# A change to a kernel

A Trainium2 kernel in raw Bass. Each change is traced through the code before it is run; then its result is given, and at the end why.

## The inputs

From the reference program:

~~~python
kernel_name = 'mk_adj_resnorm_d1_adj_r2_04b736'
_drawn_inputs = setup_inputs
def setup_inputs(seed: int=0):
    np.random.seed(seed)
    _w = jnp.asarray
    def _rec_inputs():
        import jax
        import jax.numpy as jnp
        _gk = jax.random.key(seed)
        x = 7.22e-05 + 1 * jax.random.normal(jax.random.fold_in(_gk, 1), (16, 512, 256), jnp.float32)
        _w = (1.0 + jnp.arange(512, dtype=jnp.float32)) ** (-0.5)
        _w = _w / _w.mean()
        _pij = jnp.clip(0.00390625 * _w[:, None] * _w[None, :], 0.0, 1.0)
        _a = jax.random.uniform(jax.random.fold_in(_gk, 2), (512, 512)) < _pij
        _a = jnp.logical_or(_a, jnp.swapaxes(_a, -1, -2))
        _a = jnp.logical_or(_a, jnp.eye(512, dtype=bool))
        _af = _a.astype(jnp.float32)
        _af = _af * jax.random.uniform(jax.random.fold_in(_gk, 3), (512, 512), jnp.float32, 0.05, 0.00390622)
        adj = _af
        return (x, adj)
    x, adj = _rec_inputs()
    def _L0_gnn_setup():
        import jax, jax.numpy as jnp
        import numpy as np
        B, N, D, T = (64, 128, 256, 3)
        def _lin(v, W, b):
            return jnp.einsum('...i,oi->...o', v, W) + b
        key = jax.random.key(seed)
        ks = jax.random.split(key, 12)
        s2 = 1.0 / np.sqrt(2 * D)
        s1 = 1.0 / np.sqrt(D)
        return {'x': jax.random.normal(ks[0], (B, N, D), jnp.float32), 'in_mat': jax.random.uniform(ks[1], (N, N), jnp.float32) / N, 'out_mat': jax.random.uniform(ks[2], (N, N), jnp.float32) / N, 'w3_w': jax.random.normal(ks[3], (D, 2 * D), jnp.float32) * s2, 'w3_b': jnp.zeros((D,), jnp.float32), 'u3_w': jax.random.normal(ks[4], (D, D), jnp.float32) * s1, 'u3_b': jnp.zeros((D,), jnp.float32), 'w4_w': jax.random.normal(ks[5], (D, 2 * D), jnp.float32) * s2, 'w4_b': jnp.zeros((D,), jnp.float32), 'w5_w': jax.random.normal(ks[6], (D, 2 * D), jnp.float32) * s2, 'w5_b': jnp.zeros((D,), jnp.float32), 'u5_w': jax.random.normal(ks[7], (D, D), jnp.float32) * s1, 'u5_b': jnp.zeros((D,), jnp.float32)}
    _L0_gnn_all = _L0_gnn_setup()
    _L0_gnn_in = {k: v for k, v in _L0_gnn_all.items() if k in ('w3_w', 'w3_b', 'u3_w', 'u3_b', 'w4_w', 'w4_b', 'w5_w', 'w5_b', 'u5_w', 'u5_b')}
    del _L0_gnn_all
    return {'x': x, 'adj': adj, 'L0_gnn_w3_w': _L0_gnn_in['w3_w'], 'L0_gnn_w3_b': _L0_gnn_in['w3_b'], 'L0_gnn_u3_w': _L0_gnn_in['u3_w'], 'L0_gnn_u3_b': _L0_gnn_in['u3_b'], 'L0_gnn_w4_w': _L0_gnn_in['w4_w'], 'L0_gnn_w4_b': _L0_gnn_in['w4_b'], 'L0_gnn_w5_w': _L0_gnn_in['w5_w'], 'L0_gnn_w5_b': _L0_gnn_in['w5_b'], 'L0_gnn_u5_w': _L0_gnn_in['u5_w'], 'L0_gnn_u5_b': _L0_gnn_in['u5_b']}
def setup_inputs(seed=0):
    import zlib
    import numpy as np
    out = dict(_drawn_inputs(seed))
    spreads = {'L0_gnn_w3_b': (0.0, 0.462),
     'L0_gnn_u3_b': (0.0, 0.409),
     'L0_gnn_w4_b': (0.0, 0.8),
     'L0_gnn_w5_b': (0.0, 0.1),
     'L0_gnn_u5_b': (0.0, 0.1)}
    factors = {'L0_gnn_w3_w': 3.969, 'L0_gnn_w4_w': 8.0}
    for name, (base, spread) in spreads.items():
        noise = np.random.default_rng([zlib.crc32(name.encode()), seed]).standard_normal(out[name].shape)
        drawn = base * np.exp(spread * noise) if base else spread * noise
        out[name] = jnp.asarray(drawn.astype(out[name].dtype))
    for name, factor in factors.items():
        out[name] = (out[name] * factor).astype(out[name].dtype)
    return out
~~~

## The kernel

This version passes the check below.

~~~python
from contextlib import ExitStack
import concourse.bass as bass
from concourse import mybir
def gated_graph_steps_kernel(nc: bass.Bass, x, adj, w3_w, w3_b, u3_w, u3_b, w4_w, w4_b,
                             w5_w, w5_b, u5_w, u5_b, out):
    F32 = mybir.dt.float32
    F32R = mybir.dt.float32r
    ALU = mybir.AluOpType
    ACT = mybir.ActivationFunctionType
    P = 128
    B, N, D = x.shape
    STEPS = 3
    SLOTS = 2
    PAIRS = B // SLOTS
    UNITS = STEPS * SLOTS
    NT = N // P
    DT = D // P
    HALVES = 2
    EPS = 1e-5
    LAST_STEP = UNITS - SLOTS
    QUAD = 32
    QUADS = P // QUAD
    MOVES = QUADS
    assert NT == QUADS and DT == HALVES and N == 512 and PAIRS >= 3
    def half(p, k, j):
        return 2 * UNITS * p + (2 * k + j + 1)
    def part(p, s, j):
        return 2 * SLOTS * p + (2 * s + j + 1)
    def once(p, s):
        return SLOTS * p + (s + 1)
    def summed(p, s, t):
        return SLOTS * NT * (p + 1) + (NT * s + t + 1)
    def stored(p):
        return 16 * (p + 1)
    def moved(p, k):
        return 16 * MOVES * STEPS * p + 16 * MOVES * (k // SLOTS + 1)
    def x_moved(p):
        return 16 * MOVES * (p + 1)
    ctx = ExitStack()
    with ctx:
        def sb(name, shape, dt=F32):
            return ctx.enter_context(nc.sbuf_tensor(name, shape, dt))
        def sem(name):
            return ctx.enter_context(nc.semaphore(name))
        adjT_hi = sb("adjT_hi", [P, NT, N], F32R)
        adjT_lo = sb("adjT_lo", [P, NT, N], F32R)
        WEIGHTS = ("u3", "w4", "w3", "w5", "u5")
        wT_hi = {w: sb(f"{w}T_hi", [P, DT, D], F32R) for w in WEIGHTS}
        wT_lo = {w: sb(f"{w}T_lo", [P, DT, D], F32R) for w in WEIGHTS}
        BIASES = ("w3", "w4", "w5", "u3", "u5")
        bias_in = sb("bias_in", [P, len(BIASES), DT])
        bias = sb("bias", [P, 3, DT])
        ident = sb("ident", [P, P])
        minus_half = sb("minus_half", [P, NT])
        table_scratch = sb("table_scratch", [P, 1])
        x_in = [sb(f"x_in{s}", [P, NT, D]) for s in range(SLOTS)]
        x_mixed = [sb(f"x_mixed{s}", [P, NT, D]) for s in range(SLOTS)]
        x_res = [sb(f"x_res{s}", [P, NT, D]) for s in range(SLOTS)]
        x_blocks = [sb(f"x_blocks{s}", [P, NT * D]) for s in range(SLOTS)]
        h_blocks = [sb(f"h_blocks{s}", [P, NT * D]) for s in range(SLOTS)]
        nat = [sb(f"nat{s}", [P, NT * D]) for s in range(SLOTS)]
        nat_hi = [sb(f"nat_hi{s}", [P, NT * D], F32R) for s in range(SLOTS)]
        nat_lo = [sb(f"nat_lo{s}", [P, NT * D], F32R) for s in range(SLOTS)]
        hT = [sb(f"hT{s}", [P, DT, N]) for s in range(SLOTS)]
        hT_hi = [sb(f"hT_hi{s}", [P, DT, N], F32R) for s in range(SLOTS)]
        hT_lo = [sb(f"hT_lo{s}", [P, DT, N], F32R) for s in range(SLOTS)]
        y = [sb(f"y{s}", [P, NT, D]) for s in range(SLOTS)]
        stats = [sb(f"stats{s}", [P, NT, 6]) for s in range(SLOTS)]
        moments = [sb(f"moments{s}", [P, NT, 2]) for s in range(SLOTS)]
        var_eps = [sb(f"var_eps{s}", [P, NT]) for s in range(SLOTS)]
        rstd = [sb(f"rstd{s}", [P, NT]) for s in range(SLOTS)]
        aT_hi = sb("aT_hi", [P, DT, N], F32R)
        aT_lo = sb("aT_lo", [P, DT, N], F32R)
        u_sb = sb("u_sb", [P, DT, N])
        r_sb = sb("r_sb", [P, DT, N])
        z_sb = sb("z_sb", [P, DT, N])
        v_sb = sb("v_sb", [P, DT, N])
        rh = sb("rh", [P, DT, N])
        rh_hi = sb("rh_hi", [P, DT, N], F32R)
        rh_lo = sb("rh_lo", [P, DT, N], F32R)
        change = sb("change", [P, DT, N])
        adj_in = sb("adj_in", [P, NT, N])
        w_in = {"w3": v_sb, "w4": r_sb, "w5": z_sb,
                "u3": change[:, 0, :].rearrange("p (t d) -> p t d", t=DT),
                "u5": change[:, 1, :].rearrange("p (t d) -> p t d", t=DT)}
        w_sum = {"w4": rh[:, 0, :].rearrange("p (t d) -> p t d", t=DT),
                 "w3": rh[:, 1, :].rearrange("p (t d) -> p t d", t=DT),
                 "w5": u_sb[:, 0, :].rearrange("p (t d) -> p t d", t=DT)}
        w_nat = {**w_sum, "u3": w_in["u3"], "u5": w_in["u5"]}
        banks = [ctx.enter_context(nc.psum_tensor(f"bank{i}", [P, N], F32)) for i in range(8)]
        u_bank, ra_bank, z_bank, v_bank = banks[0:2], banks[2:4], banks[4:6], banks[6:8]
        PREP = [("adj", 0, 4), ("adj", 1, 5), ("adj", 2, 6), ("adj", 3, 7),
                ("u3", 0, 4), ("w4", 0, 5), ("w3", 0, 6), ("w5", 0, 7), ("u5", 0, 0)]
        x_loaded = [sem(f"x_loaded{s}") for s in range(SLOTS)]
        x_mixed_loaded = [sem(f"x_mixed_loaded{s}") for s in range(SLOTS)]
        x_kept = [sem(f"x_kept{s}") for s in range(SLOTS)]
        hT_moved = [sem(f"hT_moved{s}") for s in range(SLOTS)]
        nat_moved = [sem(f"nat_moved{s}") for s in range(SLOTS)]
        y_stored = [sem(f"y_stored{s}") for s in range(SLOTS)]
        adj_loaded = sem("adj_loaded")
        w_loaded = {w: sem(f"{w}_loaded") for w in WEIGHTS}
        bias_loaded = sem("bias_loaded")
        prep_done = sem("prep_done")
        u_done = sem("u_done")
        r_done = sem("r_done")
        z_done = sem("z_done")
        v_done = sem("v_done")
        a_done = sem("a_done")
        prep_hi = sem("prep_hi")
        u_copied = sem("u_copied")
        r_ready = sem("r_ready")
        z_ready = sem("z_ready")
        v_ready = sem("v_ready")
        rh_hi_ready = sem("rh_hi_ready")
        h_hi_ready = sem("h_hi_ready")
        nat_hi_ready = sem("nat_hi_ready")
        a_hi_ready = sem("a_hi_ready")
        w_added = sem("w_added")
        prep_lo = sem("prep_lo")
        bias_ready = sem("bias_ready")
        r_summed = sem("r_summed")
        z_summed = sem("z_summed")
        rh_ready = sem("rh_ready")
        rh_lo_ready = sem("rh_lo_ready")
        diff_ready = sem("diff_ready")
        change_ready = sem("change_ready")
        h_ready = sem("h_ready")
        h_blocks_ready = sem("h_blocks_ready")
        x_blocks_ready = sem("x_blocks_ready")
        h_lo_ready = sem("h_lo_ready")
        nat_lo_ready = sem("nat_lo_ready")
        a_lo_ready = sem("a_lo_ready")
        y_summed = sem("y_summed")
        moments_ready = sem("moments_ready")
        var_ready = sem("var_ready")
        y_ready = sem("y_ready")
        scratch_ready = sem("scratch_ready")
        ident_zero = sem("ident_zero")
        ident_ready = sem("ident_ready")
        exponent_ready = sem("exponent_ready")
        rstd_ready = sem("rstd_ready")
        x_rows = x.rearrange("b (t p) d -> b p t d", p=P)
        x_mixed_rows = x.rearrange("b (p t) d -> b p t d", p=P)
        out_rows = out.rearrange("b (t p) d -> b p t d", p=P)
        HALF = NT * D // HALVES
        def flat_half(t, j):
            return t[:, j * HALF:(j + 1) * HALF]
        def by_quads(t, j):
            return t[:, :].rearrange("p (c a i) -> p a c i", a=QUADS, i=QUAD)[:, 2 * j:2 * j + 2]
        def nat_half(t, j):
            return t[:, :].rearrange("p (a c i) -> p a c i", a=QUADS, i=QUAD)[:, 2 * j:2 * j + 2]
        def flat(t):
            return t[:, :, :].rearrange("p t d -> p (t d)")
        block = ctx.enter_context(nc.Block())
        @block.sync
        def _(sp):
            def move_h(p, k):
                s = k % SLOTS
                sp.wait_ge(h_blocks_ready, half(p, k, 1))
                for a in range(QUADS):
                    sp.dma_start(nat[s][:, a * D:(a + 1) * D],
                                 h_blocks[s][a * QUAD:(a + 1) * QUAD, :].rearrange("j (b x) -> j b x", b=QUADS)
                                 ).then_inc(nat_moved[s], 16)
            def move_x(p, s):
                sp.wait_ge(x_blocks_ready, part(p, s, 1))
                for q in range(QUADS):
                    sp.dma_start(hT[s][:, :, q * P:(q + 1) * P],
                                 x_blocks[s][q * QUAD:(q + 1) * QUAD, :].rearrange("i (a d n) -> i a d n",
                                                                                  a=QUADS, d=DT)
                                 ).then_inc(hT_moved[s], 16)
            def load_x(b, s):
                sp.dma_start(x_in[s][:, :, :], x_rows[b]).then_inc(x_loaded[s], 16)
                sp.dma_start(x_mixed[s][:, :, :], x_mixed_rows[b]).then_inc(x_mixed_loaded[s], 16)
            load_x(0, 0)
            sp.dma_start(adj_in[:, :, :], adj.rearrange("(t p) m -> p t m", p=P)).then_inc(adj_loaded, 16)
            load_x(1, 1)
            for w, src in (("w3", w3_w), ("w5", w5_w)):
                sp.dma_start(w_in[w][:, :, :], src.rearrange("(t p) i -> p t i", p=P)).then_inc(w_loaded[w], 16)
            for s in range(SLOTS):
                move_x(0, s)
            def pair(p, last):
                sp.wait_ge(y_summed, summed(p - 1, 1, NT - 1))
                for s in range(SLOTS):
                    sp.dma_start(x_res[s][:, :, :], x_in[s][:, :, :]).then_inc(x_kept[s], 16)
                if not last:
                    sp.wait_ge(x_kept[0], 16 * p + 16)
                    sp.wait_ge(x_kept[1], 16 * p + 16)
                    sp.wait_ge(nat_lo_ready, half(p, 1, 1))
                    sp.wait_ge(x_blocks_ready, part(p, 1, 1))
                    for s in range(SLOTS):
                        load_x(SLOTS * p + (SLOTS + s), s)
                for k in range(UNITS):
                    move_h(p, k)
                    if k >= LAST_STEP and not last:
                        move_x(p + 1, k % SLOTS)
                for s in range(SLOTS):
                    sp.wait_ge(y_ready, once(p, s))
                    sp.dma_start(out_rows[SLOTS * p + s], y[s][:, :, :]).then_inc(y_stored[s], 16)
            with sp.Fori(0, PAIRS - 1) as p:
                pair(p, False)
            pair(PAIRS - 1, True)
            for s in range(SLOTS):
                sp.wait_ge(y_stored[s], stored(PAIRS))
        @block.gpsimd
        def _(pool):
            nc.gpsimd.memset(table_scratch[:, :], 0.0).then_inc(scratch_ready, 1)
            pool.sem_inc(y_summed, SLOTS * NT)
            for s in range(SLOTS):
                pool.sem_inc(y_stored[s], 16)
            nc.gpsimd.memset(ident[:, :], 0.0).then_inc(ident_zero, 1)
            pool.wait_ge(ident_zero, 1)
            nc.gpsimd.affine_select(out=ident[:, :], in_=ident[:, :], compare_op=ALU.not_equal, fill=1.0, base=0,
                                    pattern=[[-1, P]], channel_multiplier=1).then_inc(ident_ready, 1)
            for i, src in enumerate((w3_b, w4_b, w5_b, u3_b, u5_b)):
                pool.dma_start(bias_in[:, i, :], src.rearrange("(t p) -> p t", p=P),
                               allow_slow_non_contiguous=True).then_inc(bias_loaded, 16)
            nc.gpsimd.memset(minus_half[:, :], -0.5).then_inc(exponent_ready, 1)
            pool.wait_ge(exponent_ready, 1)
            def pair(p):
                for s in range(SLOTS):
                    pool.wait_ge(var_ready, once(p, s))
                    nc.gpsimd.tensor_tensor(rstd[s][:, :], var_eps[s][:, :], minus_half[:, :],
                                            ALU.pow).then_inc(rstd_ready, 1)
            with pool.Fori(0, PAIRS) as p:
                pair(p)
        @block.tensor
        def _(pe):
            def product(bank, w_hi, w_lo, m_hi, m_lo, first, last):
                nc.tensor.matmul(bank[:, :], w_hi, m_hi, start=first, stop=False)
                nc.tensor.matmul(bank[:, :], w_hi, m_lo, start=False, stop=False)
                return nc.tensor.matmul(bank[:, :], w_lo, m_hi, start=False, stop=last)
            def weigh(bank, w, j, m_hi, m_lo, first=True, last=True):
                for d in range(DT):
                    cols = slice(j * P, (j + 1) * P)
                    done = product(bank, wT_hi[w][:, d, cols], wT_lo[w][:, d, cols], m_hi[:, d, :], m_lo[:, d, :],
                                   first and d == 0, last and d == DT - 1)
                return done
            def adjacency(p, k, j, first=False):
                s = k % SLOTS
                if not first:
                    pe.wait_ge(r_ready, half(p, k - 1, j))
                for t in range(NT):
                    if j == 0 and t == 0:
                        pe.wait_ge(nat_lo_ready, half(p, k, 1))
                    if j == 0 and first:
                        pe.wait_ge(prep_lo, t + 1)
                    hi, lo = (n[s][:, t * D + j * P:t * D + (j + 1) * P] for n in (nat_hi, nat_lo))
                    done = product(ra_bank[j], hi, lo, adjT_hi[:, t, :], adjT_lo[:, t, :], t == 0, t == NT - 1)
                done.then_inc(a_done, 1)
            def prepare(q):
                what, i, bank = PREP[q]
                if what == "adj":
                    tiles = [adj_in[:, t, i * P:(i + 1) * P] for t in range(NT)]
                else:
                    tiles = [w_nat[what][:, t, d * P:(d + 1) * P] for d in range(DT) for t in range(DT)]
                for n, tile in enumerate(tiles):
                    done = nc.tensor.transpose(banks[bank][:, n * P:(n + 1) * P], tile, ident[:, :])
                done.then_inc(prep_done, 1)
            pe.wait_ge(ident_ready, 1)
            pe.wait_ge(adj_loaded, 16)
            for q in range(4):
                prepare(q)
            adjacency(0, 0, 0, first=True)
            for q in range(4, len(PREP)):
                if PREP[q][0] in w_sum:
                    pe.wait_ge(w_added, 1 + list(w_sum).index(PREP[q][0]))
                else:
                    pe.wait_ge(w_loaded[PREP[q][0]], 16)
                prepare(q)
            adjacency(0, 0, 1, first=True)
            pe.wait_ge(prep_lo, len(PREP))
            def pair(p, last):
                for k in range(UNITS):
                    s = k % SLOTS
                    pe.wait_ge(h_lo_ready, half(p, k, 1))
                    for j in range(HALVES):
                        weigh(u_bank[j], "u3", j, hT_hi[s], hT_lo[s]).then_inc(u_done, 1)
                    pe.wait_ge(a_lo_ready, half(p, k, 1))
                    for j in range(HALVES):
                        weigh(ra_bank[j], "w4", j, aT_hi, aT_lo).then_inc(r_done, 1)
                    if k > 0:
                        pe.wait_ge(z_ready, half(p, k - 1, 1))
                    for j in range(HALVES):
                        weigh(z_bank[j], "w3", j, aT_hi, aT_lo).then_inc(z_done, 1)
                    if k > 0:
                        pe.wait_ge(v_ready, half(p, k - 1, 1))
                    for j in range(HALVES):
                        weigh(v_bank[j], "w5", j, aT_hi, aT_lo, last=False)
                    pe.wait_ge(rh_lo_ready, half(p, k, 1))
                    for j in range(HALVES):
                        weigh(v_bank[j], "u5", j, rh_hi, rh_lo, first=False).then_inc(v_done, 1)
                    if k < UNITS - 1 or not last:
                        for j in range(HALVES):
                            adjacency(p, k + 1, j)
                if not last:
                    pe.wait_ge(z_ready, half(p, UNITS - 1, 1))
                    pe.wait_ge(v_ready, half(p, UNITS - 1, 1))
            with pe.Fori(0, PAIRS - 1) as p:
                pair(p, False)
            pair(PAIRS - 1, True)
        @block.scalar
        def _(act):
            for w, src in (("u3", u3_w), ("w4", w4_w), ("u5", u5_w)):
                act.dma_start(w_in[w][:, :, :], src.rearrange("(t p) i -> p t i", p=P)).then_inc(w_loaded[w], 16)
            def state_hi(p, k, s, j):
                nc.scalar.copy(hT_hi[s][:, j, :], hT[s][:, j, :]).then_inc(h_hi_ready, 1)
            def x_state_hi(p, s):
                act.wait_ge(hT_moved[s], x_moved(p))
                for j in range(HALVES):
                    state_hi(p, s, s, j)
            def new_rows(p, s):
                act.wait_ge(x_loaded[s], 16 * p + 16)
                for j in range(HALVES):
                    nc.scalar.copy(flat_half(nat_hi[s], j), flat_half(flat(x_in[s]), j)).then_inc(nat_hi_ready, 1)
            def a_high(p, k, j):
                act.wait_ge(a_done, half(p, k, j))
                nc.scalar.copy(aT_hi[:, j, :], ra_bank[j][:, :]).then_inc(a_hi_ready, 1)
            def load_table():
                nc.scalar.activation(table_scratch[:, :], table_scratch[:, :], ACT.Sigmoid)
            act.wait_ge(scratch_ready, 1)
            load_table()
            new_rows(0, 0)
            for q, (what, i, bank) in enumerate(PREP):
                if q == 4:
                    x_state_hi(0, 0)
                    a_high(0, 0, 0)
                act.wait_ge(prep_done, q + 1)
                dst = adjT_hi[:, i, :] if what == "adj" else flat(wT_hi[what])
                nc.scalar.copy(dst, banks[bank][:, :]).then_inc(prep_hi, 1)
            a_high(0, 0, 1)
            new_rows(0, 1)
            act.wait_ge(bias_ready, 3)
            act.wait_ge(prep_lo, len(PREP))
            def pair(p, last):
                def candidate(k):
                    for j in range(HALVES):
                        act.wait_ge(v_done, half(p, k, j))
                        nc.scalar.activation(v_sb[:, j, :], v_bank[j][:, :], ACT.Tanh,
                                             bias=bias[:, 2, j:j + 1]).then_inc(v_ready, 1)
                for k in range(UNITS):
                    s = k % SLOTS
                    for j in range(HALVES):
                        act.wait_ge(u_done, half(p, k, j))
                        nc.scalar.copy(u_sb[:, j, :], u_bank[j][:, :]).then_inc(u_copied, 1)
                    if 0 < k <= LAST_STEP:
                        for j in range(HALVES):
                            act.wait_ge(h_ready, half(p, k - 1, j))
                            state_hi(p, k + 1, 1 - s, j)
                    for j in range(HALVES):
                        act.wait_ge(r_summed, half(p, k, j))
                        nc.scalar.activation(r_sb[:, j, :], ra_bank[j][:, :], ACT.Sigmoid,
                                             bias=bias[:, 1, j:j + 1]).then_inc(r_ready, 1)
                    for j in range(HALVES):
                        act.wait_ge(rh_ready, half(p, k, j))
                        nc.scalar.copy(rh_hi[:, j, :], rh[:, j, :]).then_inc(rh_hi_ready, 1)
                    for j in range(HALVES):
                        act.wait_ge(z_summed, half(p, k, j))
                        nc.scalar.activation(z_sb[:, j, :], z_bank[j][:, :], ACT.Sigmoid,
                                             bias=bias[:, 0, j:j + 1]).then_inc(z_ready, 1)
                    if 0 < k <= LAST_STEP:
                        act.wait_ge(nat_moved[1 - s], moved(p, k - 1))
                        for j in range(HALVES):
                            nc.scalar.copy(by_quads(nat_hi[1 - s], j),
                                           nat_half(nat[1 - s], j)).then_inc(nat_hi_ready, 1)
                    if k == 0:
                        x_state_hi(p, 1)
                    if k >= LAST_STEP and not last:
                        new_rows(p + 1, k % SLOTS)
                    if k == UNITS - 1 and not last:
                        x_state_hi(p + 1, 0)
                    candidate(k)
                    if k < UNITS - 1 or not last:
                        for j in range(HALVES):
                            a_high(p, k + 1, j)
            with act.Fori(0, PAIRS - 1) as p:
                load_table()
                pair(p, False)
            pair(PAIRS - 1, True)
        @block.vector
        def _(dve):
            def new_rows_low(p, s):
                for j in range(HALVES):
                    dve.wait_ge(nat_hi_ready, half(p, s, j))
                    nc.vector.tensor_tensor(flat_half(nat_lo[s], j), flat_half(flat(x_in[s]), j),
                                            flat_half(nat_hi[s], j), ALU.subtract).then_inc(nat_lo_ready, 1)
            def transpose_x(p, s):
                dve.wait_ge(x_mixed_loaded[s], 16 * p + 16)
                for d in range(DT):
                    nc.vector.transpose(
                        x_blocks[s][:, :].rearrange("p (a d r t) -> p d a t r", a=QUADS, d=DT, t=NT)[:, d],
                        x_mixed[s][:, :, :].rearrange("p t (d i a) -> p d a t i", d=DT, a=QUADS)[:, d],
                    ).then_inc(x_blocks_ready, 1)
            def state_low(p, k, s):
                for j in range(HALVES):
                    dve.wait_ge(h_hi_ready, half(p, k, j))
                    nc.vector.tensor_tensor(hT_lo[s][:, j, :], hT[s][:, j, :], hT_hi[s][:, j, :],
                                            ALU.subtract).then_inc(h_lo_ready, 1)
            def a_low(p, k, j):
                dve.wait_ge(a_hi_ready, half(p, k, j))
                nc.vector.tensor_tensor(aT_lo[:, j, :], ra_bank[j][:, :], aT_hi[:, j, :],
                                        ALU.subtract).then_inc(a_lo_ready, 1)
            def prepare_low(q):
                what, i, bank = PREP[q]
                hi, lo = (adjT_hi[:, i, :], adjT_lo[:, i, :]) if what == "adj" else \
                    (flat(wT_hi[what]), flat(wT_lo[what]))
                dve.wait_ge(prep_hi, q + 1)
                nc.vector.tensor_tensor(lo, banks[bank][:, :], hi, ALU.subtract).then_inc(prep_lo, 1)
            transpose_x(0, 0)
            new_rows_low(0, 0)
            for q in range(4):
                prepare_low(q)
            for w, total in w_sum.items():
                dve.wait_ge(w_loaded[w], 16)
                nc.vector.tensor_tensor(total, w_in[w][:, :, 0:D], w_in[w][:, :, D:2 * D],
                                        ALU.add).then_inc(w_added, 1)
            transpose_x(0, 1)
            dve.wait_ge(bias_loaded, 16 * len(BIASES))
            for i, (a, b) in enumerate((("w3", "u3"), ("w4", "u3"), ("w5", "u5"))):
                nc.vector.tensor_tensor(bias[:, i, :], bias_in[:, BIASES.index(a), :],
                                        bias_in[:, BIASES.index(b), :], ALU.add).then_inc(bias_ready, 1)
            a_low(0, 0, 0)
            for q in range(4, len(PREP)):
                prepare_low(q)
            state_low(0, 0, 0)
            a_low(0, 0, 1)
            new_rows_low(0, 1)
            def pair(p, first, last):
                def update(k):
                    s = k % SLOTS
                    def diff(j):
                        dve.wait_ge(v_ready, half(p, k, j))
                        nc.vector.tensor_tensor(change[:, j, :], v_sb[:, j, :], hT[s][:, j, :],
                                                ALU.subtract).then_inc(diff_ready, 1)
                    def gate(j):
                        dve.wait_ge(diff_ready, half(p, k, j))
                        dve.wait_ge(z_ready, half(p, k, j))
                        nc.vector.tensor_tensor(change[:, j, :], z_sb[:, j, :], change[:, j, :],
                                                ALU.mult).then_inc(change_ready, 1)
                    def add(j):
                        dve.wait_ge(change_ready, half(p, k, j))
                        nc.vector.tensor_tensor(hT[s][:, j, :], hT[s][:, j, :], change[:, j, :],
                                                ALU.add).then_inc(h_ready, 1)
                    def blocks(j):
                        dve.wait_ge(h_ready, half(p, k, j))
                        nc.vector.transpose(
                            h_blocks[s][:, :].rearrange("p (b t d i) -> p d b t i", b=QUADS, t=NT, d=DT)[:, j],
                            hT[s][:, j, :].rearrange("p (t j b) -> p b t j", t=NT, b=QUADS),
                        ).then_inc(h_blocks_ready, 1)
                    diff(0)
                    gate(0)
                    diff(1)
                    add(0)
                    gate(1)
                    blocks(0)
                    add(1)
                    blocks(1)
                def residual(p, s):
                    dve.wait_ge(y_stored[s], stored(p))
                    dve.wait_ge(x_kept[s], 16 * p + 16)
                    dve.wait_ge(nat_moved[s], moved(p, LAST_STEP + s))
                    h_rows = nat[s][:, :].rearrange("p (a t d i) -> p t d a i", a=QUADS, t=NT, d=DT)
                    for t in range(NT):
                        x_row, y_row = (n[s][:, t, :].rearrange("p (d a i) -> p d a i", d=DT, a=QUADS)
                                        for n in (x_res, y))
                        nc.vector.tensor_tensor(y_row, h_rows[:, t], x_row, ALU.add).then_inc(y_summed, 1)
                def statistics(p, s):
                    for t in range(NT):
                        dve.wait_ge(y_summed, summed(p, s, t))
                        nc.vector.bn_stats(stats[s][:, t, :], y[s][:, t, :])
                    dve.drain()
                    for t in range(NT):
                        done = nc.vector.bn_aggr(moments[s][:, t, :], stats[s][:, t, :])
                    done.then_inc(moments_ready, 1)
                    dve.wait_ge(moments_ready, once(p, s))
                    nc.vector.tensor_scalar(var_eps[s][:, :], moments[s][:, :, 1], EPS, None,
                                            ALU.add).then_inc(var_ready, 1)
                def normalise(p, s):
                    dve.wait_ge(rstd_ready, once(p, s))
                    for t in range(NT):
                        done = nc.vector.tensor_scalar(y[s][:, t, :], y[s][:, t, :], moments[s][:, t, 0:1],
                                                       rstd[s][:, t:t + 1], ALU.subtract, ALU.mult)
                    done.then_inc(y_ready, 1)
                for k in range(UNITS):
                    s = k % SLOTS
                    if k == UNITS - 1:
                        finish = (p, 0)
                    elif k == 0 and not first:
                        finish = (p - 1, 1)
                    else:
                        finish = None
                    for j in range(HALVES):
                        dve.wait_ge(r_done, half(p, k, j))
                        dve.wait_ge(u_copied, half(p, k, j))
                        nc.vector.tensor_tensor(ra_bank[j][:, :], ra_bank[j][:, :], u_sb[:, j, :],
                                                ALU.add).then_inc(r_summed, 1)
                    for j in range(HALVES):
                        dve.wait_ge(r_ready, half(p, k, j))
                        nc.vector.tensor_tensor(rh[:, j, :], r_sb[:, j, :], hT[s][:, j, :],
                                                ALU.mult).then_inc(rh_ready, 1)
                    for j in range(HALVES):
                        dve.wait_ge(rh_hi_ready, half(p, k, j))
                        nc.vector.tensor_tensor(rh_lo[:, j, :], rh[:, j, :], rh_hi[:, j, :],
                                                ALU.subtract).then_inc(rh_lo_ready, 1)
                    for j in range(HALVES):
                        dve.wait_ge(z_done, half(p, k, j))
                        nc.vector.tensor_tensor(z_bank[j][:, :], z_bank[j][:, :], u_sb[:, j, :],
                                                ALU.add).then_inc(z_summed, 1)
                    if 0 < k <= LAST_STEP:
                        state_low(p, k + 1, 1 - s)
                        for j in range(HALVES):
                            dve.wait_ge(nat_hi_ready, half(p, k + 1, j))
                            nc.vector.tensor_tensor(by_quads(nat_lo[1 - s], j), nat_half(nat[1 - s], j),
                                                    by_quads(nat_hi[1 - s], j),
                                                    ALU.subtract).then_inc(nat_lo_ready, 1)
                    if finish:
                        residual(*finish)
                        statistics(*finish)
                    if k == 0:
                        state_low(p, 1, 1)
                    if k in (2, 3) and not last:
                        transpose_x(p + 1, k - 2)
                    if k >= LAST_STEP and not last:
                        new_rows_low(p + 1, k % SLOTS)
                    if k == UNITS - 1 and not last:
                        state_low(p, UNITS, 0)
                    if finish:
                        normalise(*finish)
                    update(k)
                    if k < UNITS - 1 or not last:
                        for j in range(HALVES):
                            a_low(p, k + 1, j)
                if last:
                    residual(p, 1)
                    statistics(p, 1)
                    normalise(p, 1)
            pair(0, True, False)
            with dve.Fori(1, PAIRS - 1) as p:
                pair(p, False, False)
            pair(PAIRS - 1, False, True)
_INS = ['x', 'adj', 'L0_gnn_w3_w', 'L0_gnn_w3_b', 'L0_gnn_u3_w', 'L0_gnn_u3_b', 'L0_gnn_w4_w', 'L0_gnn_w4_b',
        'L0_gnn_w5_w', 'L0_gnn_w5_b', 'L0_gnn_u5_w', 'L0_gnn_u5_b']
_OUTS = [((16, 512, 256), 'float32')]
def kernel(**inputs):
    import numpy as _np
    import concourse.bacc as _bacc
    from concourse import mybir as _mybir
    from concourse.bass_utils import run_bass_kernel_spmd as _run
    nc = _bacc.Bacc("TRN2", target_bir_lowering=False, num_devices=1)
    arrays, args = {}, []
    for name in _INS:
        a = _np.ascontiguousarray(inputs[name])
        arrays[f"in_{name}_dram"] = a
        args.append(nc.dram_tensor(f"in_{name}_dram", a.shape, _mybir.dt.from_np(a.dtype), kind="ExternalInput").ap())
    for i, (shape, dtype) in enumerate(_OUTS):
        dt = _mybir.dt.from_np(_np.dtype(dtype))
        args.append(nc.dram_tensor(f"out_{i}_dram", shape, dt, kind="ExternalOutput").ap())
    gated_graph_steps_kernel(nc, *args)
    r = _run(nc, [arrays], core_ids=[0])
    return r.results[0]["out_0_dram"]
~~~

## The check

Each version is built for the chip and then run in the instruction-level simulator with its race detector on. The run must end, and the outputs must be finite and agree with the reference within bounds. A version can fail by a data race, a semaphore race, a deadlock, NaN or inf, wrong values, a read of memory that it has not written, or a refusal by the build. The simulator fills memory that was never written with NaN and refuses most reads of bytes that still belong to an earlier tile. The race detector takes semaphore waits and drains, with what follows from them, as order. Queue order serves between TensorE's matmuls and transposes, except in the row-tile case below; on another engine it does not order a compute instruction's write after an earlier compute instruction's read, whatever the distance. It also counts as data races, when nothing orders them, two engines on one PSUM bank and 32-partition quadrant, reads included; two matmuls from different row tiles of one tiling mode into one bank and quadrant; and two Pool instructions in which different Q7 cores both read or both write the same 16 partitions, the cores being counted from each operand's start partition. A wait on an engine's compute instruction covers its earlier compute instructions. Most reads of SBUF or PSUM bytes last written under another tensor's name are refused, padding included.

## Change 1, to the kernel above

~~~diff
--- before.py
+++ after.py
@@ -168,16 +168,13 @@
                                  x_blocks[s][q * QUAD:(q + 1) * QUAD, :].rearrange("i (a d n) -> i a d n",
                                                                                   a=QUADS, d=DT)
                                  ).then_inc(hT_moved[s], 16)
-            def load_x(b, s):
-                sp.dma_start(x_in[s][:, :, :], x_rows[b]).then_inc(x_loaded[s], 16)
-                sp.dma_start(x_mixed[s][:, :, :], x_mixed_rows[b]).then_inc(x_mixed_loaded[s], 16)
-            load_x(0, 0)
             sp.dma_start(adj_in[:, :, :], adj.rearrange("(t p) m -> p t m", p=P)).then_inc(adj_loaded, 16)
-            load_x(1, 1)
-            for w, src in (("w3", w3_w), ("w5", w5_w)):
-                sp.dma_start(w_in[w][:, :, :], src.rearrange("(t p) i -> p t i", p=P)).then_inc(w_loaded[w], 16)
-            for s in range(SLOTS):
-                move_x(0, s)
+            sp.dma_start(x_in[0][:, :, :], x_rows[0]).then_inc(x_loaded[0], 16)
+            sp.dma_start(x_mixed[0][:, :, :], x_mixed_rows[0]).then_inc(x_mixed_loaded[0], 16)
+            move_x(0, 0)
+            sp.dma_start(x_mixed[1][:, :, :], x_mixed_rows[1]).then_inc(x_mixed_loaded[1], 16)
+            sp.dma_start(x_in[1][:, :, :], x_rows[1]).then_inc(x_loaded[1], 16)
+            move_x(0, 1)
             def pair(p, last):
                 sp.wait_ge(y_summed, summed(p - 1, 1, NT - 1))
                 for s in range(SLOTS):
@@ -187,12 +184,17 @@
                     sp.wait_ge(x_kept[1], 16 * p + 16)
                     sp.wait_ge(nat_lo_ready, half(p, 1, 1))
                     sp.wait_ge(x_blocks_ready, part(p, 1, 1))
-                    for s in range(SLOTS):
-                        load_x(SLOTS * p + (SLOTS + s), s)
                 for k in range(UNITS):
                     move_h(p, k)
                     if k >= LAST_STEP and not last:
                         move_x(p + 1, k % SLOTS)
+                    if k < LAST_STEP and not last:
+                        s = k % SLOTS
+                        row = SLOTS * p + (SLOTS + s)
+                        if k < SLOTS:
+                            sp.dma_start(x_mixed[s][:, :, :], x_mixed_rows[row]).then_inc(x_mixed_loaded[s], 16)
+                        else:
+                            sp.dma_start(x_in[s][:, :, :], x_rows[row]).then_inc(x_loaded[s], 16)
                 for s in range(SLOTS):
                     sp.wait_ge(y_ready, once(p, s))
                     sp.dma_start(out_rows[SLOTS * p + s], y[s][:, :, :]).then_inc(y_stored[s], 16)
@@ -211,6 +213,9 @@
             pool.wait_ge(ident_zero, 1)
             nc.gpsimd.affine_select(out=ident[:, :], in_=ident[:, :], compare_op=ALU.not_equal, fill=1.0, base=0,
                                     pattern=[[-1, P]], channel_multiplier=1).then_inc(ident_ready, 1)
+            pool.wait_ge(x_loaded[0], 16)
+            for w, src in (("u3", u3_w), ("w4", w4_w), ("w3", w3_w), ("w5", w5_w), ("u5", u5_w)):
+                pool.dma_start(w_in[w][:, :, :], src.rearrange("(t p) i -> p t i", p=P)).then_inc(w_loaded[w], 16)
             for i, src in enumerate((w3_b, w4_b, w5_b, u3_b, u5_b)):
                 pool.dma_start(bias_in[:, i, :], src.rearrange("(t p) -> p t", p=P),
                                allow_slow_non_contiguous=True).then_inc(bias_loaded, 16)
@@ -300,8 +305,6 @@
             pair(PAIRS - 1, True)
         @block.scalar
         def _(act):
-            for w, src in (("u3", u3_w), ("w4", w4_w), ("u5", u5_w)):
-                act.dma_start(w_in[w][:, :, :], src.rearrange("(t p) i -> p t i", p=P)).then_inc(w_loaded[w], 16)
             def state_hi(p, k, s, j):
                 nc.scalar.copy(hT_hi[s][:, j, :], hT[s][:, j, :]).then_inc(h_hi_ready, 1)
             def x_state_hi(p, s):
@@ -426,6 +429,7 @@
             new_rows_low(0, 1)
             def pair(p, first, last):
                 def update(k):
+                    more = k < UNITS - 1 or not last
                     s = k % SLOTS
                     def diff(j):
                         dve.wait_ge(v_ready, half(p, k, j))
@@ -451,8 +455,13 @@
                     diff(1)
                     add(0)
                     gate(1)
-                    blocks(0)
+                    if not more:
+                        blocks(0)
                     add(1)
+                    if more:
+                        a_low(p, k + 1, 0)
+                        blocks(0)
+                        a_low(p, k + 1, 1)
                     blocks(1)
                 def residual(p, s):
                     dve.wait_ge(y_stored[s], stored(p))
@@ -517,18 +526,15 @@
                         statistics(*finish)
                     if k == 0:
                         state_low(p, 1, 1)
-                    if k in (2, 3) and not last:
-                        transpose_x(p + 1, k - 2)
+                    if k in (3, 4) and not last:
+                        transpose_x(p + 1, k - 3)
                     if k >= LAST_STEP and not last:
                         new_rows_low(p + 1, k % SLOTS)
                     if k == UNITS - 1 and not last:
                         state_low(p, UNITS, 0)
+                    update(k)
                     if finish:
                         normalise(*finish)
-                    update(k)
-                    if k < UNITS - 1 or not last:
-                        for j in range(HALVES):
-                            a_low(p, k + 1, j)
                 if last:
                     residual(p, 1)
                     statistics(p, 1)
~~~

### Trace

1. The hunks, in order.
- H1 (SP prologue): `load_x` and the w3/w5 loads go; the order becomes adj, `x_in[0]`, `x_mixed[0]`, `move_x(0, 0)`, `x_mixed[1]`, `x_in[1]`, `move_x(0, 1)`. Touches `x_loaded`, `x_mixed_loaded`, `adj_loaded`, `w_loaded`, `hT_moved`, `x_blocks_ready`.
- H2 (SP `pair`): the next pair's loads move into the k loop after `move_h(p, k)`: `x_mixed[s]` at k=0,1 and `x_in[s]` at k=2,3.
- H3 (Pool): `wait_ge(x_loaded[0], 16)`, then five weight DMAs into `w_in` on `w_loaded[w]`.
- H4 (ACT): its three weight DMAs go.
- H5 (DVE `update`): `a_low(p, k+1, 0/1)` moves between `add(1)`, `blocks(0)` and `blocks(1)`. Touches `ra_bank`, `aT_lo`, `a_hi_ready`, `a_lo_ready`.
- H6 (DVE `pair`): `transpose_x` moves to k=3,4 and `normalise` moves after `update`.

Constants: UNITS=6, LAST_STEP=4, PAIRS=8, half = 12p+2k+j+1, part = 4p+2s+j+1.

2. H1 and H3, prologue. Can anything block? `move_x(0, 0)` waits for `x_blocks_ready` ≥ 2. DVE's first call, `transpose_x(0, 0)`, needs only `x_mixed_loaded[0]` ≥ 16, whose DMA is issued just before. SP then issues the slot 1 loads and waits for ≥ 4. DVE reaches `transpose_x(0, 1)` after `w_loaded` ≥ 16 for w4, w3 and w5. Pool issues those after `x_loaded[0]` ≥ 16, whose DMA precedes SP's first wait. The chain has no cycle.

3. H3, legality and readers. All weight tensors are fp32 on both sides, with no cast and no transpose, and GpSimd may issue plain DMAs. Each `w_loaded[w]` still gets exactly one increment of 16. PE waits `w_loaded` (u3, u5) or `w_added`; DVE waits `w_loaded` before its sums. The removed ACT and SP blocks held no waits. The weight DMAs read DRAM and write `v_sb`, `r_sb`, `z_sb` and the halves of `change`, disjoint from `ident` and `minus_half`. ACT's first compute write to `r_sb` follows `act.wait_ge(prep_lo, len(PREP))`, which follows the DVE sums and the PE transposes through `prep_hi` and `prep_done`.

4. H2, indices. `k < 4` gives k=0: `x_mixed[0]`, k=1: `x_mixed[1]`, k=2: `x_in[0]`, k=3: `x_in[1]`. `row` = 2p+2+s gives 2,3 for p=0, 8,9 for p=3 and 14,15 for p=6. Each semaphore gains 16 per pair, matching `16 * p + 16` evaluated at p+1.

5. H2, are the old readers finished before the overwrite? The waits at the head of `pair` remain. `x_kept` ≥ 16p+16 covers the `x_res` copy. `nat_lo_ready` ≥ 12p+4 covers `new_rows_low(p, 0/1)` and, through `nat_hi_ready`, ACT's `new_rows`. `x_blocks_ready` ≥ 4p+4 covers both transposes of `x_mixed`. All three precede the loads on SP.

6. H2, can the new increments confuse a wait? It is enough that the waits on `x_loaded[s]` at 16p+16 (ACT `new_rows`, Pool's 16 for p=0) precede the next increment. ACT's precedes it through `nat_lo_ready`. Pool's wait precedes the weight DMAs, then `w_added`, then everything in pair 0. One DMA is in flight per semaphore at a time.

7. H6 with H2, `transpose_x(p+1, 0)` at k=3. It needs the load issued after `move_h(p, 0)`, which needs `h_blocks_ready` ≥ 12p+2 from `update(0)`, earlier on DVE. Slot 1 at k=4 needs `update(1)`. ACT `new_rows(p+1, 0)` at k=4 needs the load after `move_h(p, 2)`; k=5 needs `move_h(p, 3)`. All are earlier units. `move_x(p+1, 0)` follows `move_h(p, 4)` and waits ≥ 4p+6, given at k=3; `move_x(p+1, 1)` waits 4p+8, given at k=4. The old reader of `x_blocks[s]`, `move_x(p, s)`, is complete through `hT_moved` → `h_hi_ready` → `state_low`, done by k=0.

8. H5, can `a_low(p, k+1, ·)` before `blocks(1)` of unit k deadlock? It needs `a_hi_ready` from `a_high(p, k+1, j)`, which needs `a_done` from `adjacency(p, k+1, j)`. That waits `r_ready` half(p,k,j) and `nat_lo_ready` half(p,k+1,1). DVE emits the latter earlier in the same iteration (the `by_quads` subtract for k=1..4, `new_rows_low` for k+1 = 1 or 6). On ACT, `a_high` follows `candidate(k)`. ACT's earlier waits at k on SP's DMAs are `nat_moved[1-s]` for unit k−1, `x_loaded` at k=4 and k=5 (loads issued after `move_h(p, 2)` and `move_h(p, 3)`), `hT_moved[0]` at k=5 (after `move_h(p, 4)`), and at k=0 `hT_moved[1]` (after `move_h(p-1, 5)`, whose `blocks(1)` is in the previous iteration). None needs the blocks of unit k. The order closes.

9. H5, data. `a_low` reads `ra_bank[j]` after ACT's copy (`a_hi_ready`). PE's next write to that bank waits `a_lo_ready` half(p,k+1,1), which covers both halves. `aT_lo` is overwritten after `a_done` of k+1, later on TensorE than the unit k matmuls that read it. `blocks(j)` keeps its `h_ready` wait. The overwrite of `h_blocks[s]` against `move_h(k-2)` is covered by `nat_moved` → `nat_hi_ready`, waited in iteration k−1, or by `residual` for units 4 and 5; unit 0 follows `residual(p-1, 0)` and unit 1 follows `residual(p-1, 1)`.

10. H5, does a read by `blocks` lose its order against a later write? On DVE, `add` of unit k+2 rewrites `hT[s]`. Chain: `blocks(1)` → `h_blocks_ready` → `move_h(k)` → `nat_moved` → ACT copy → `nat_hi_ready` → DVE wait at k+1. For k=4,5 the writer is `move_x`, issued after `move_h`'s wait on half(p,k,1); `blocks(1)` is still the last of the two increments. `change` is rewritten by `diff(j)` of k+1, which waits `v_ready` of k+1; ACT waits `h_ready` of unit k first for k+1 in 1..4. For k+1 = 5 or 6, `add(j)` must be covered otherwise: `blocks(j)` holds `dve.wait_ge(h_ready, half(p, k, j))` on DVE itself, for both halves.

11. H6, `normalise` after `update`. At k=5 it finishes (p,0); at k=0 it finishes (p−1,1). SP waits `y_ready` once(p,1) = 2p+2 at the end of pair p, before `move_h(p+1, 0)`. That value now comes after `update(0)` of pair p+1. Does that update need SP's pair p+1? It needs `v_ready` of unit 0 and `a_hi_ready` of unit 1. ACT's `x_state_hi(p+1, 1)` needs `move_x(p+1, 1)`, issued inside SP's pair p; `nat_lo_ready` for unit 1 came at k=5. `residual(p, 1)` needs `x_kept` 16p+16, `y_stored[1]` 16(p+1) (the store of pair p−1 plus the seed) and `move_h(p, 5)`, all earlier on SP. There is no cycle. `blocks` of unit 0 rewrites `h_blocks[0]`, free as in step 9.

12. `normalise` data. It waits `rstd_ready` once(p,s); `moments` was waited in `statistics`, and the `drain` there orders the `bn_stats` reads of `y`. The next `bn_aggr` into `moments[s]` follows `residual`'s `y_stored` wait, which follows `y_ready`. Last pair: at k=5 `more` is false, so the order is `blocks(0)`, `add(1)`, `blocks(1)`, `normalise(7, 0)`, then slot 1. `y_ready` rises in order 15, 16. `a_low` runs for exactly the same (p,k) set as before.

13. Weighing. No fault was found: counts are unchanged, no cycle forms, and no arithmetic changed. The riskiest new access is `a_low(p, k+1, 0)` reading `ra_bank[0]` ahead of `blocks`, closed by `dve.wait_ge(a_hi_ready, half(p, k, j))` and PE's `a_lo_ready` wait. Next is the later `y_ready`, closed in step 11. The forecast is a pass.

Verdict before the run: it passes the check (chance of passing: 85 in 100).

### Result

The version failed with a data race.

~~~text
RaceCondition: Single-core race (core 0)
READ(x_in1) without proper synchronization with prior op WRITE(x_in1) that updates x_loaded1 to 16, but this READ only waited on x_loaded1 >= 0. Both are SDMA packets (numbered per (queue, engine) ring, over the whole run, in the order their producers registered them): prior is packets on HWDGE queue of SP (qSPDynamicHW) engines 0,1,2,3,4,5,6,7,8,9,10,11,12,13,14,15 (#8 on engine 0); current is packets on HWDGE queue of SP (qSPDynamicHW) engines 0,1,2,3,4,5,6,7,8,9,10,11,12,13,14,15 (#14 on engine 0): same ring (engine 0), but no packet from #8 up to (not including) #14 carries DMB, and a bit  [cut]
Prior Instruction I-61 :  SP DMACopy out=[dt.float32@x_in1_set:[[1024, 128], [256, 4], [1, 256]]] in=[dt.float32@in_x_dram_set+131072:[[256, 128], [32768, 4], [1, 256]]] queue=qSPDynamicHW mode=Copy oob_is_err=True cce_op=AluOpType.bypass single_packet=False ant_dge_precooked=True  update:S[x_loaded1]+=16
Current Instruction I-78 :  SP DMACopy out=[dt.float32@x_res1_set:[[1024, 128], [1, 1024]]] in=[dt.float32@x_in1_set:[[1024, 128], [1, 1024]]] queue=qSPDynamicHW mode=Copy oob_is_err=True cce_op=AluOpType.bypass single_packet=False ant_dge_precooked=False  update:S[x_kept1]+=16
~~~

## Trying a fix

The message sets the load of `x_in[1]` (I-61, packet #8 on engine 0) against the `x_res[1]` copy (I-78, #14), which has waited only for `x_loaded1 >= 0`; its end is cut. SP itself never waits on `x_loaded`. At p=0 its `y_summed` wait asks for 8, exactly Pool's seed. Before the change `x_in[1]` preceded `x_mixed[1]`, so `x_mixed_loaded[1]`, waited by `transpose_x(0, 1)` and passed on through `move_x(0, 1)`, also covered it. H1 reversed those two loads; same-ring order does not put a read after an earlier write. `x_in[0]` still precedes `x_mixed[0]`; later pairs are covered because `new_rows_low` precedes the `y_summed` increments. SP needs completion of the slot 1 load: one prologue wait supplies it and keeps the new load order.

~~~diff
--- before.py
+++ after.py
@@ -176,4 +176,5 @@
             sp.dma_start(x_in[1][:, :, :], x_rows[1]).then_inc(x_loaded[1], 16)
             move_x(0, 1)
+            sp.wait_ge(x_loaded[1], 16)
             def pair(p, last):
                 sp.wait_ge(y_summed, summed(p - 1, 1, NT - 1))
~~~

The wait puts the full `x_in[1]` load before both `x_res` copies of pair 0. Its only increment so far is the load already issued on SP, so it cannot block, and the next increment is issued by SP at k=3, after the wait. No count or space changes. The remaining risk is a fault in the moved `a_low`, `normalise` or `transpose_x` that this race hid; recounting their waits found none, so a pass is likely. Chance of passing: 88 in 100.

The patched version passed the check.

The run confirms the cause: with one wait on SP the race is gone, and the moved `a_low`, `normalise` and `transpose_x` passed with it. The patched version was not run on a chip. The patch cures the fault and keeps the new load order. SP's copy into `x_res[0]` now also waits for slot 1's load, which it does not need. A wait per slot directly before each copy would avoid that.

## Why change 1 failed

The Trainium skill, "DMA: Bandwidth & Descriptors", gives the rule: a shared queue does not order a read after an earlier DMA's write; only the completion semaphore does. It also states that a semaphore increment lands after every earlier write of its engine. Both loads span 128 partitions and so all 16 engines; that protected the copy before the change. A chip is therefore exposed too: stale bytes if the load is late (not run).

The trace in hindsight. Step 1 recorded the new order "`x_mixed[1]`, `x_in[1]`", but step 2 asked only "Can anything block?" and closed on "The chain has no cycle." No step asked whether every reader of `x_in[1]` waits for the moved load. Step 5 met the copy only as an old reader ("`x_kept` ≥ 16p+16 covers the `x_res` copy") and did not ask whether its source had landed. Step 3's "The removed ACT and SP blocks held no waits" is true, but the removed `load_x` carried an issue order on which the copy relied.

Step 13's "No fault was found" is false as a result. Its "riskiest new access" was also the wrong one. Step 8's "earlier in the same iteration" holds only for k=1..4: for k=0 `new_rows_low` ran in the prologue or at k=5 of the pair before, and for k=5 it ran at k=4. Both are still earlier on DVE, so step 8's conclusion stands.

To carry over. When a change reorders loads on one DMA queue, list every reader of each loaded buffer, DMA copies included, and find the completion wait that covers it on every trip, the first included, where a seeded semaphore passes at once. A wait on one DMA's semaphore does not cover a DMA issued after it.
